# Re-planned attention pipeline: deeper lead, three score buffers, single-buffered weights and small PSUM pools, moved projections and prefetches

A Trainium2 kernel in Tile, reviewed for correctness before it was run.

## The reference

~~~python
import numpy as np
import jax
import jax.numpy as jnp
def _softmax(x, axis=-1):
    return jax.nn.softmax(x, axis=axis)
def _gelu(x):
    return jax.nn.gelu(x, approximate=True)
def _silu(x):
    return jax.nn.silu(x)
def _sigmoid(x):
    return jax.nn.sigmoid(x)
def _layernorm(x, axis=-1, eps=1e-05):
    m = jnp.mean(x, axis=axis, keepdims=True)
    v = jnp.var(x, axis=axis, keepdims=True)
    return (x - m) / jnp.sqrt(v + eps)
def _scatter_add(tgt, idx, src, axis=0):
    return tgt.at[idx].add(src)
def _segment_sum(src, seg, n):
    return jax.ops.segment_sum(src, seg, n)
kernel_name = 'mk_prb_d1_jaxref_r8_60bc6a'
def setup_inputs(seed: int=0):
    np.random.seed(seed)
    _w = jnp.asarray
    def _L0_attn_setup():
        import jax, jax.numpy as jnp
        import numpy as np
        H = 16
        D = 128
        key = jax.random.key(seed)
        k1, k2, k3 = jax.random.split(key, 3)
        B, S, dim = (2, 256, 256)
        x = jax.random.normal(k1, (B, S, dim), dtype=jnp.float32)
        Wqkv = jax.random.normal(k2, ((H + 2 * H) * D, dim), dtype=jnp.float32) * 0.02
        Wout = jax.random.normal(k3, (dim, H * D), dtype=jnp.float32) * 0.02
        return {'x': x, 'Wqkv': Wqkv, 'Wout': Wout}
    _L0_attn_in = _L0_attn_setup()
    def _L0_ffn_setup():
        import jax, jax.numpy as jnp
        import numpy as np
        EPS = 1e-08
        def _quantize(w):
            gamma = jnp.mean(jnp.abs(w))
            return jnp.clip(jnp.round(w / (gamma + EPS)), -1.0, 1.0)
        def _bitlinear(x, w):
            return jnp.matmul(x, _quantize(w).T)
        key = jax.random.key(seed)
        k1, k2, k3, k4 = jax.random.split(key, 4)
        d, h = (256, 704)
        x = jax.random.normal(k1, (4, 256, d), dtype=jnp.float32)
        w1 = jax.random.normal(k2, (h, d), dtype=jnp.float32)
        w2 = jax.random.normal(k3, (h, d), dtype=jnp.float32)
        w3 = jax.random.normal(k4, (d, h), dtype=jnp.float32)
        return {'x': x, 'w1': w1, 'w2': w2, 'w3': w3}
    _L0_ffn_in = _L0_ffn_setup()
    _d = {'L0_attn_x': _L0_attn_in['x'], 'L0_attn_Wqkv': _L0_attn_in['Wqkv'], 'L0_attn_Wout': _L0_attn_in['Wout'], 'L0_ffn_w1': _L0_ffn_in['w1'], 'L0_ffn_w2': _L0_ffn_in['w2'], 'L0_ffn_w3': _L0_ffn_in['w3']}
    _x0 = _d['L0_attn_x']
    _d['L0_attn_x'] = jax.random.normal(jax.random.fold_in(jax.random.key(seed), 1), (1, 2048, 256), dtype=_x0.dtype)
    del _x0
    return _d
def reference(L0_attn_x, L0_attn_Wqkv, L0_attn_Wout, L0_ffn_w1, L0_ffn_w2, L0_ffn_w3):
    def _L0_attn_ref(x, Wqkv, Wout):
        import jax, jax.numpy as jnp
        import numpy as np
        H = 16
        D = 128
        B, S, _ = x.shape
        qkv = jnp.einsum('bsd,ed->bse', x, Wqkv)
        qkv = qkv.reshape(B, S, 3 * H, D)
        q = qkv[:, :, :H]
        k = qkv[:, :, H:2 * H]
        v = qkv[:, :, 2 * H:]
        logits = jnp.einsum('bqhd,bkhd->bhqk', q, k) * D ** (-0.5)
        w = jax.nn.softmax(logits.astype(jnp.float32), axis=-1).astype(logits.dtype)
        out = jnp.einsum('bhqk,bkhd->bqhd', w, v).reshape(B, S, H * D)
        return jnp.einsum('bse,de->bsd', out, Wout)
    def _L0_ffn_ref(x, w1, w2, w3):
        import jax, jax.numpy as jnp
        import numpy as np
        EPS = 1e-08
        def _quantize(w):
            gamma = jnp.mean(jnp.abs(w))
            return jnp.clip(jnp.round(w / (gamma + EPS)), -1.0, 1.0)
        def _bitlinear(x, w):
            return jnp.matmul(x, _quantize(w).T)
        x1 = _bitlinear(x, w1)
        x2 = _bitlinear(x, w2)
        hidden = jax.nn.sigmoid(x1) * x2
        return _bitlinear(hidden, w3)
    x = L0_attn_x
    xn = _layernorm(x, axis=-1)
    x = x + _L0_attn_ref(xn, L0_attn_Wqkv, L0_attn_Wout) + _L0_ffn_ref(xn, L0_ffn_w1, L0_ffn_w2, L0_ffn_w3)
    return x
_drawn_inputs = setup_inputs
def setup_inputs(seed=0):
    import zlib
    import numpy as np
    out = dict(_drawn_inputs(seed))
    spreads = {}
    factors = {'L0_attn_Wqkv': 8.0, 'L0_attn_Wout': 8.0}
    for name, (base, spread) in spreads.items():
        noise = np.random.default_rng([zlib.crc32(name.encode()), seed]).standard_normal(out[name].shape)
        drawn = base * np.exp(spread * noise) if base else spread * noise
        out[name] = jnp.asarray(drawn.astype(out[name].dtype))
    for name, factor in factors.items():
        out[name] = (out[name] * factor).astype(out[name].dtype)
    return out
~~~

## The kernel before

This version passed the check below.

~~~python
from contextlib import ExitStack
import concourse.bass as bass
import concourse.tile as tile
from concourse import mybir
from concourse.masks import make_identity
from concourse._compat import with_exitstack
F32 = mybir.dt.float32
AF = mybir.ActivationFunctionType
ALU = mybir.AluOpType
AX = mybir.AxisListType
LN_EPS = 1e-05
Q_EPS = 1e-08
@with_exitstack
def layernorm_attention_bitffn_kernel(
    ctx: ExitStack,
    tc: tile.TileContext,
    x: bass.AP,
    wqkvT: bass.AP,
    woutT: bass.AP,
    w1T: bass.AP,
    w2T: bass.AP,
    w3T: bass.AP,
    out: bass.AP,
):
    nc = tc.nc
    P = 128
    S, DM = x.shape
    FF = w1T.shape[1]
    D = P
    HD = woutT.shape[0]
    H = HD // D
    KC = DM // P
    QB = 512
    NB = S // QB
    TB = QB // P
    NKT = S // P
    KQ = NKT // TB
    HALF = S // 2
    FC = -(-FF // P)
    G = 2
    SCALE = D ** -0.5
    LEAD = TB + 1
    const = ctx.enter_context(tc.tile_pool(name="const", bufs=1))
    wpool = ctx.enter_context(tc.tile_pool(name="wpool", bufs=2))
    kvpool = ctx.enter_context(tc.tile_pool(name="kvpool", bufs=2))
    small = ctx.enter_context(tc.tile_pool(name="small", bufs=4))
    ps_s = ctx.enter_context(tc.tile_pool(name="ps_s", bufs=2, space=bass.MemoryType.PSUM))
    ps_av = ctx.enter_context(tc.tile_pool(name="ps_av", bufs=2, space=bass.MemoryType.PSUM))
    ps_m = ctx.enter_context(tc.tile_pool(name="ps_m", bufs=2, space=bass.MemoryType.PSUM))
    ident = const.tile([P, P], F32, tag="ident", name="ident")
    make_identity(nc, ident)
    ys = [const.tile([P, TB, DM], F32, tag=f"y{c}", name=f"y{c}") for c in range(NB)]
    xnT = const.tile([P, KC, S], F32, tag="xnT", name="xnT")
    for c in range(NB):
        nc.sync.dma_start(
            ys[c], x[c * QB : (c + 1) * QB, :].rearrange("(t p) d -> p t d", p=P)
        )
    weights = {}
    def load_weights(g: int, what: str):
        if what == "o":
            w = wpool.tile([P, G, DM], F32, tag="wo", name=f"wo{g}")
            src = woutT[g * G * D : (g + 1) * G * D, :].rearrange("(h p) e -> p h e", p=P)
        else:
            w = wpool.tile([P, KC, G * D], F32, tag=f"w{what}", name=f"w{what}{g}")
            lo = "qkv".index(what) * HD + g * G * D
            src = wqkvT[:, lo : lo + G * D].rearrange("(c p) e -> p c e", p=P)
        nc.sync.dma_start(w, src)
        weights[g, what] = w
    kTs, qTs, vs = {}, {}, {}
    xnT_k = xnT.rearrange("p d (k j r) -> p d j k r", j=P // 32, r=32)
    def k_piece(h: int, c: int):
        if c == 0:
            kTs[h] = kvpool.tile([P, S], F32, tag="kT", name=f"kT{h}")
        w = weights[h // G, "k"]
        pm = ps_m.tile([P, QB], F32, tag="m", name=f"pk{h}_{c}")
        for d in range(KC):
            nc.tensor.matmul(
                pm, w[:, d, bass.ts(h % G, D)], xnT_k[:, d, c],
                start=(d == 0), stop=(d == KC - 1),
            )
        nc.scalar.copy(kTs[h][:, bass.ts(c, QB)], pm)
    def q_piece(h: int, c: int):
        w = weights[h // G, "q"]
        pm = ps_m.tile([P, QB], F32, tag="m", name=f"pq{h}_{c}")
        for d in range(KC):
            nc.tensor.matmul(
                pm, w[:, d, bass.ts(h % G, D)], xnT[:, d, bass.ts(c, QB)],
                start=(d == 0), stop=(d == KC - 1),
            )
        qT = kvpool.tile([P, QB], F32, tag="qT", name=f"qT{h}_{c}", bufs=NB + 1)
        nc.scalar.activation(qT, pm, AF.Copy, scale=SCALE)
        qTs[h, c] = qT
    def v_piece(g: int, i: int):
        w = weights[g, "v"]
        pm = ps_m.tile([P, 2, G * D], F32, tag="m", name=f"pv{g}_{i}")
        for j in range(2):
            for d in range(KC):
                nc.tensor.matmul(
                    pm[:, j, :], xnT[:, d, bass.ts(2 * i + j, P)], w[:, d, :],
                    start=(d == 0), stop=(d == KC - 1),
                )
        v = kvpool.tile([P, 2, G * D], F32, tag="v", name=f"v{g}_{i}", bufs=NKT // 2 + 4)
        nc.scalar.copy(v, pm)
        vs[g, i] = v
    NV = NKT // 2
    with tc.tile_pool(name="ffn", bufs=2) as fp, tc.tile_pool(name="ffw", bufs=1) as fw:
        w1s = fw.tile([P, KC, FF], F32, tag="w1", name="w1s")
        w2s = fw.tile([P, KC, FF], F32, tag="w2", name="w2s")
        w3s = fw.tile([P, FC, DM], F32, tag="w3", name="w3s")
        whole = FF // P
        rest = FF - whole * P
        for what in "vkqo":
            load_weights(0, what)
        nc.sync.dma_start(w1s, w1T.rearrange("(c p) f -> p c f", p=P))
        nc.sync.dma_start(w2s, w2T.rearrange("(c p) f -> p c f", p=P))
        if rest:
            nc.gpsimd.memset(w3s[:, whole, :], 0.0)
        nc.sync.dma_start(
            w3s[:, :whole, :], w3T[: whole * P, :].rearrange("(c p) e -> p c e", p=P)
        )
        if rest:
            nc.sync.dma_start(w3s[:rest, whole, :], w3T[whole * P :, :])
        for c in range(NB):
            y = ys[c]
            mv = small.tile([P, TB, 2], F32, tag="mv", name=f"mv{c}")
            for t in range(TB):
                st = small.tile([P, 6], F32, tag="st", name=f"st{c}_{t}")
                nc.vector.bn_stats(st, y[:, t, :])
                nc.vector.bn_aggr(mv[:, t, :], st)
            ve = small.tile([P, TB], F32, tag="ve", name=f"ve{c}")
            nc.vector.tensor_scalar(ve, mv[:, :, 1], LN_EPS, None, ALU.add)
            sd = small.tile([P, TB], F32, tag="sd", name=f"sd{c}")
            nc.scalar.activation(sd, ve, AF.Sqrt)
            r0 = small.tile([P, TB], F32, tag="r0", name=f"r0{c}")
            nc.vector.reciprocal(r0, sd)
            e0 = small.tile([P, TB], F32, tag="e0", name=f"e0{c}")
            nc.vector.tensor_tensor(e0, r0, r0, ALU.mult)
            nc.vector.tensor_tensor(e0, e0, ve, ALU.mult)
            nc.vector.tensor_scalar(e0, e0, -0.5, 1.5, ALU.mult, ALU.add)
            rstd = small.tile([P, TB], F32, tag="rstd", name=f"rstd{c}")
            nc.vector.tensor_tensor(rstd, r0, e0, ALU.mult)
            xn = fp.tile([P, TB, DM], F32, tag="xn", name=f"xn{c}")
            for t in range(TB):
                nc.vector.tensor_scalar(
                    xn[:, t, :], y[:, t, :], mv[:, t, 0:1], rstd[:, t : t + 1],
                    ALU.subtract, ALU.mult,
                )
            for d in range(KC):
                pt = ps_m.tile([P, QB], F32, tag="m", name=f"pxn{c}_{d}")
                for t in range(TB):
                    nc.tensor.transpose(pt[:, bass.ts(t, P)], xn[:, t, bass.ts(d, P)], ident)
                nc.scalar.copy(xnT[:, d, bass.ts(c, QB)], pt)
        asum = fw.tile([P, 3], F32, tag="asum", name="asum")
        for i, w in enumerate((w1s, w2s, w3s)):
            nc.vector.tensor_reduce(
                asum[:, i : i + 1], w.rearrange("p c f -> p (c f)"), AX.X, ALU.add,
                apply_absolute_value=True,
            )
        ones = fw.tile([P, P], F32, tag="ones", name="ones")
        nc.gpsimd.memset(ones, 1.0)
        pg = ps_m.tile([P, QB], F32, tag="m", name="pg")
        nc.tensor.matmul(pg[:, :3], ones, asum, start=True, stop=True)
        pos = fw.tile([P, 3], F32, tag="pos", name="pos")
        neg = fw.tile([P, 3], F32, tag="neg", name="neg")
        nc.vector.tensor_scalar(
            pos, pg[:, :3], 0.5 / (FF * DM), 0.5 * Q_EPS, ALU.mult, ALU.add
        )
        nc.vector.tensor_scalar(neg, pos, -1.0, None, ALU.mult)
        for i, w in enumerate((w1s, w2s, w3s)):
            wf = w.rearrange("p c f -> p (c f)")
            low = fp.tile([P, FC * DM], F32, tag="low", name=f"low{i}", bufs=1)
            lo = low[:, : wf.shape[1]]
            nc.vector.tensor_scalar(lo, wf, neg[:, i : i + 1], None, ALU.is_lt)
            nc.vector.scalar_tensor_tensor(
                wf, wf, pos[:, i : i + 1], lo, ALU.is_gt, ALU.subtract
            )
        for i in range(NV):
            v_piece(0, i)
        for c in range(NB):
            k_piece(0, c)
        for c in range(NB):
            q_piece(0, c)
        for c in range(NB):
            hid = fp.tile([P, FC, QB], F32, tag="hid", name=f"hid{c}")
            for f in range(FC):
                m = min(P, FF - f * P)
                ph = ps_s.tile([P, 2, QB], F32, tag="s", name=f"ph{c}_{f}")
                for j, w in enumerate((w1s, w2s)):
                    for d in range(KC):
                        nc.tensor.matmul(
                            ph[:m, j, :], w[:, d, f * P : f * P + m], xnT[:, d, bass.ts(c, QB)],
                            start=(d == 0), stop=(d == KC - 1),
                        )
                sg = fp.tile([P, QB], F32, tag="sg", name=f"sg{c}_{f}")
                nc.scalar.activation(sg[:m], ph[:m, 0, :], AF.Sigmoid)
                nc.vector.tensor_tensor(hid[:m, f, :], sg[:m], ph[:m, 1, :], ALU.mult)
            for u in range(TB // 2):
                po = ps_m.tile([P, 2, DM], F32, tag="m", name=f"pf{c}_{u}")
                for j in range(2):
                    t = 2 * u + j
                    for f in range(FC):
                        m = min(P, FF - f * P)
                        nc.tensor.matmul(
                            po[:, j, :], hid[:m, f, bass.ts(t, P)], w3s[:m, f, :],
                            start=(f == 0), stop=(f == FC - 1),
                        )
                nc.vector.tensor_tensor(
                    ys[c][:, 2 * u : 2 * u + 2, :], po, ys[c][:, 2 * u : 2 * u + 2, :], ALU.add
                )
    ppool = ctx.enter_context(tc.tile_pool(name="ppool", bufs=2))
    apool = ctx.enter_context(tc.tile_pool(name="apool", bufs=2))
    bounce = ctx.enter_context(tc.tile_pool(name="bounce", bufs=6, space=bass.MemoryType.DRAM))
    NQ = P // 32
    blocks = [(h, b) for h in range(H) for b in range(NB)]
    sums, rinvs, oTs, parts, pTs, avs = {}, {}, {}, {}, {}, {}
    def scores(v: int):
        n, t = divmod(v, TB)
        h, b = blocks[n]
        halves = []
        mx = small.tile([P, 2], F32, tag="mx", name=f"mx{v}")
        for i in range(2):
            s = ps_s.tile([P, HALF], F32, tag="s", name=f"s{v}_{i}")
            for j in range(HALF // QB):
                nc.tensor.matmul(
                    s[:, bass.ts(j, QB)], qTs[h, b][:, bass.ts(t, P)],
                    kTs[h][:, i * HALF + j * QB : i * HALF + (j + 1) * QB],
                    start=True, stop=True,
                )
            nc.vector.tensor_reduce(mx[:, i : i + 1], s, AX.X, ALU.max)
            halves.append(s)
        nm = small.tile([P, 1], F32, tag="nm", name=f"nm{v}")
        nc.vector.tensor_reduce(nm, mx, AX.X, ALU.max, negate=True)
        if t == 0:
            sums[n] = small.tile([P, TB, 2], F32, tag="sum", name=f"sum{n}")
        p = ppool.tile([P, S], F32, tag="p", name=f"p{v}")
        part = ppool.tile([P, NQ, S // NQ], F32, tag="part", name=f"part{v}")
        for i, s in enumerate(halves):
            nc.scalar.activation(
                p[:, bass.ts(i, HALF)], s, AF.Exp, bias=nm,
                accum_out=sums[n][:, t, i : i + 1],
            )
            row = bounce.tile([P, HALF], F32, tag="row", name=f"row{v}_{i}")
            nc.scalar.dma_start(row, p[:, bass.ts(i, HALF)])
            for j in range(NQ // 2):
                nc.sync.dma_start(
                    part[bass.ts(i * NQ // 2 + j, 32)],
                    row[:, bass.ts(j, S // NQ)].rearrange("(g r) x -> r g x", r=32),
                )
        parts[v] = part
        if t == TB - 1:
            ri = small.tile([P, TB], F32, tag="ri", name=f"ri{n}")
            nc.vector.tensor_tensor(ri, sums[n][:, :, 0], sums[n][:, :, 1], ALU.add)
            nc.vector.reciprocal(ri, ri)
            rinvs[n] = ri
    def transposed(v: int):
        n, t = divmod(v, TB)
        if t == 0:
            pTs[n] = apool.tile([P, TB, NQ, S // NQ], F32, tag="pT", name=f"pT{n}")
        part = parts.pop(v)
        for g in range(0, NQ, 2):
            nc.vector.transpose(pTs[n][:, t, g : g + 2], part[:, g : g + 2])
    def weighted(n: int, k: int):
        h, b = blocks[n]
        if k == 0:
            avs[n] = ps_av.tile([P, QB], F32, tag="av", name=f"av{n}")
        nc.tensor.matmul(
            avs[n], vs[h // G, k // 2][:, k % 2, bass.ts(h % G, D)],
            pTs[n].rearrange("p t g (k q) -> p (t g) k q", q=32)[:, :, k, :],
            start=(k == 0), stop=(k == NKT - 1),
        )
        if k == NKT - 1:
            oT = apool.tile([P, QB], F32, tag="oT", name=f"oT{n}")
            nc.scalar.copy(oT, avs.pop(n))
            oTs[n] = oT
    def projected(n: int, u: int):
        h, b = blocks[n]
        pm = ps_m.tile([P, 2, DM], F32, tag="m", name=f"po{n}_{u}")
        for j in range(2):
            nc.tensor.matmul(
                pm[:, j, :], oTs[n][:, bass.ts(2 * u + j, P)], weights[h // G, "o"][:, h % G, :],
                start=True, stop=True,
            )
        for j in range(2):
            t = 2 * u + j
            nc.vector.scalar_tensor_tensor(
                ys[b][:, t, :], pm[:, j, :], rinvs[n][:, t : t + 1], ys[b][:, t, :],
                ALU.mult, ALU.add,
            )
        if u == TB // 2 - 1 and h == H - 1:
            nc.sync.dma_start(
                out[b * QB : (b + 1) * QB, :].rearrange("(t p) d -> p t d", p=P), ys[b]
            )
    NBK = len(blocks)
    GB = G * NB
    V_AT = [(GB - 3, 0), (GB - 3, 2), (GB - 2, 0), (GB - 2, 2)] + [(GB - 1, t) for t in (1, 1, 2, 2)]
    with tc.manual_schedule():
        for u in range(-LEAD, NBK * TB):
            n, t = divmod(u, TB)
            v = u + LEAD
            if v < NBK * TB:
                scores(v)
            if u >= 0:
                for k in range(t * KQ, (t + 1) * KQ):
                    weighted(n, k)
            if 0 < v <= NBK * TB:
                transposed(v - 1)
            if u >= 0 and t < TB // 2 and n:
                projected(n - 1, t)
            if v < NBK * TB:
                nv, tv = divmod(v, TB)
                h, b = blocks[nv]
                if h + 1 < H and tv in (1, 3):
                    (k_piece if tv == 1 else q_piece)(h + 1, b)
                if v % (GB * TB) == 0 and (g := v // (GB * TB) + 1) < H // G:
                    load_weights(g, "k")
                    load_weights(g, "q")
            if u >= 0:
                g = n // GB + 1
                if g < H // G:
                    if u % (GB * TB) == TB:
                        load_weights(g, "v")
                        load_weights(g, "o")
                    for i, at in enumerate(V_AT):
                        if at == (n % GB, t):
                            v_piece(g, i)
        for u in range(TB // 2):
            projected(NBK - 1, u)
def kernel(**inputs):
    import numpy as _np
    import concourse.bacc as _bacc
    import concourse.tile as _tile
    from concourse import mybir as _mybir
    from concourse.bass_utils import run_bass_kernel_spmd as _run
    x = _np.asarray(inputs["L0_attn_x"])
    laid = {
        "x": x.reshape(x.shape[1:]),
        "wqkvT": _np.asarray(inputs["L0_attn_Wqkv"]).T,
        "woutT": _np.asarray(inputs["L0_attn_Wout"]).T,
        "w1T": _np.asarray(inputs["L0_ffn_w1"]).T,
        "w2T": _np.asarray(inputs["L0_ffn_w2"]).T,
        "w3T": _np.asarray(inputs["L0_ffn_w3"]).T,
    }
    nc = _bacc.Bacc("TRN2", target_bir_lowering=False, num_devices=1)
    arrays, args = {}, []
    for name, a in laid.items():
        a = _np.ascontiguousarray(a)
        arrays[f"in_{name}_dram"] = a
        args.append(
            nc.dram_tensor(
                f"in_{name}_dram", a.shape, _mybir.dt.from_np(a.dtype), kind="ExternalInput"
            ).ap()
        )
    args.append(
        nc.dram_tensor(
            "out_0_dram", laid["x"].shape, _mybir.dt.from_np(x.dtype), kind="ExternalOutput"
        ).ap()
    )
    with _tile.TileContext(nc) as tc:
        layernorm_attention_bitffn_kernel(tc, *args)
    r = _run(nc, [arrays], core_ids=[0])
    return r.results[0]["out_0_dram"].reshape(x.shape)
~~~

## The change

The change gives the score tiles a third two-bank PSUM buffer and pays for it by cutting the accumulator and general PSUM pools to one bank each. The lead grows to six steps, so each bounce through DRAM has two steps before its transpose. Group 0's value pieces and most of head 0's query pieces move from the prologue into the pipeline's fill steps, and the later pieces are spread one per step. The q, k and v weights drop to one buffer, with each load placed after the last use of the previous group, while the output weights keep two.

~~~diff
--- before.py
+++ after.py
@@ -38,16 +38,16 @@
     HALF = S // 2
     FC = -(-FF // P)
     G = 2
     SCALE = D ** -0.5
-    LEAD = TB + 1
+    LEAD = TB + 2
     const = ctx.enter_context(tc.tile_pool(name="const", bufs=1))
-    wpool = ctx.enter_context(tc.tile_pool(name="wpool", bufs=2))
+    wpool = ctx.enter_context(tc.tile_pool(name="wpool", bufs=1))
     kvpool = ctx.enter_context(tc.tile_pool(name="kvpool", bufs=2))
     small = ctx.enter_context(tc.tile_pool(name="small", bufs=4))
-    ps_s = ctx.enter_context(tc.tile_pool(name="ps_s", bufs=2, space=bass.MemoryType.PSUM))
-    ps_av = ctx.enter_context(tc.tile_pool(name="ps_av", bufs=2, space=bass.MemoryType.PSUM))
-    ps_m = ctx.enter_context(tc.tile_pool(name="ps_m", bufs=2, space=bass.MemoryType.PSUM))
+    ps_s = ctx.enter_context(tc.tile_pool(name="ps_s", bufs=3, space=bass.MemoryType.PSUM))
+    ps_av = ctx.enter_context(tc.tile_pool(name="ps_av", bufs=1, space=bass.MemoryType.PSUM))
+    ps_m = ctx.enter_context(tc.tile_pool(name="ps_m", bufs=1, space=bass.MemoryType.PSUM))
     ident = const.tile([P, P], F32, tag="ident", name="ident")
     make_identity(nc, ident)
     ys = [const.tile([P, TB, DM], F32, tag=f"y{c}", name=f"y{c}") for c in range(NB)]
     xnT = const.tile([P, KC, S], F32, tag="xnT", name="xnT")
@@ -57,9 +57,9 @@
         )
     weights = {}
     def load_weights(g: int, what: str):
         if what == "o":
-            w = wpool.tile([P, G, DM], F32, tag="wo", name=f"wo{g}")
+            w = wpool.tile([P, G, DM], F32, tag="wo", name=f"wo{g}", bufs=2)
             src = woutT[g * G * D : (g + 1) * G * D, :].rearrange("(h p) e -> p h e", p=P)
         else:
             w = wpool.tile([P, KC, G * D], F32, tag=f"w{what}", name=f"w{what}{g}")
             lo = "qkv".index(what) * HD + g * G * D
@@ -89,8 +89,9 @@
             )
         qT = kvpool.tile([P, QB], F32, tag="qT", name=f"qT{h}_{c}", bufs=NB + 1)
         nc.scalar.activation(qT, pm, AF.Copy, scale=SCALE)
         qTs[h, c] = qT
+    NV = NKT // 2
     def v_piece(g: int, i: int):
         w = weights[g, "v"]
         pm = ps_m.tile([P, 2, G * D], F32, tag="m", name=f"pv{g}_{i}")
         for j in range(2):
@@ -98,12 +99,11 @@
                 nc.tensor.matmul(
                     pm[:, j, :], xnT[:, d, bass.ts(2 * i + j, P)], w[:, d, :],
                     start=(d == 0), stop=(d == KC - 1),
                 )
-        v = kvpool.tile([P, 2, G * D], F32, tag="v", name=f"v{g}_{i}", bufs=NKT // 2 + 4)
+        v = kvpool.tile([P, 2, G * D], F32, tag="v", name=f"v{g}_{i}", bufs=2 * NV)
         nc.scalar.copy(v, pm)
         vs[g, i] = v
-    NV = NKT // 2
     with tc.tile_pool(name="ffn", bufs=2) as fp, tc.tile_pool(name="ffw", bufs=1) as fw:
         w1s = fw.tile([P, KC, FF], F32, tag="w1", name="w1s")
         w2s = fw.tile([P, KC, FF], F32, tag="w2", name="w2s")
         w3s = fw.tile([P, FC, DM], F32, tag="w3", name="w3s")
@@ -145,12 +145,12 @@
                     xn[:, t, :], y[:, t, :], mv[:, t, 0:1], rstd[:, t : t + 1],
                     ALU.subtract, ALU.mult,
                 )
             for d in range(KC):
-                pt = ps_m.tile([P, QB], F32, tag="m", name=f"pxn{c}_{d}")
+                pt = ps_s.tile([P, 2, QB], F32, tag="s", name=f"pxn{c}_{d}")
                 for t in range(TB):
-                    nc.tensor.transpose(pt[:, bass.ts(t, P)], xn[:, t, bass.ts(d, P)], ident)
-                nc.scalar.copy(xnT[:, d, bass.ts(c, QB)], pt)
+                    nc.tensor.transpose(pt[:, 0, bass.ts(t, P)], xn[:, t, bass.ts(d, P)], ident)
+                nc.scalar.copy(xnT[:, d, bass.ts(c, QB)], pt[:, 0])
         asum = fw.tile([P, 3], F32, tag="asum", name="asum")
         for i, w in enumerate((w1s, w2s, w3s)):
             nc.vector.tensor_reduce(
                 asum[:, i : i + 1], w.rearrange("p c f -> p (c f)"), AX.X, ALU.add,
@@ -173,14 +173,11 @@
             nc.vector.tensor_scalar(lo, wf, neg[:, i : i + 1], None, ALU.is_lt)
             nc.vector.scalar_tensor_tensor(
                 wf, wf, pos[:, i : i + 1], lo, ALU.is_gt, ALU.subtract
             )
-        for i in range(NV):
-            v_piece(0, i)
         for c in range(NB):
             k_piece(0, c)
-        for c in range(NB):
-            q_piece(0, c)
+        q_piece(0, 0)
         for c in range(NB):
             hid = fp.tile([P, FC, QB], F32, tag="hid", name=f"hid{c}")
             for f in range(FC):
                 m = min(P, FF - f * P)
@@ -194,9 +191,11 @@
                 sg = fp.tile([P, QB], F32, tag="sg", name=f"sg{c}_{f}")
                 nc.scalar.activation(sg[:m], ph[:m, 0, :], AF.Sigmoid)
                 nc.vector.tensor_tensor(hid[:m, f, :], sg[:m], ph[:m, 1, :], ALU.mult)
             for u in range(TB // 2):
-                po = ps_m.tile([P, 2, DM], F32, tag="m", name=f"pf{c}_{u}")
+                po = (ps_m, ps_av)[u % 2].tile(
+                    [P, 2, DM], F32, tag=("m", "av")[u % 2], name=f"pf{c}_{u}"
+                )
                 for j in range(2):
                     t = 2 * u + j
                     for f in range(FC):
                         m = min(P, FF - f * P)
@@ -231,28 +230,27 @@
         nm = small.tile([P, 1], F32, tag="nm", name=f"nm{v}")
         nc.vector.tensor_reduce(nm, mx, AX.X, ALU.max, negate=True)
         if t == 0:
             sums[n] = small.tile([P, TB, 2], F32, tag="sum", name=f"sum{n}")
-        p = ppool.tile([P, S], F32, tag="p", name=f"p{v}")
-        part = ppool.tile([P, NQ, S // NQ], F32, tag="part", name=f"part{v}")
+        part = ppool.tile([P, NQ, S // NQ], F32, tag="part", name=f"part{v}", bufs=3)
         for i, s in enumerate(halves):
+            p = ppool.tile([P, HALF], F32, tag="p", name=f"p{v}_{i}", bufs=3)
             nc.scalar.activation(
-                p[:, bass.ts(i, HALF)], s, AF.Exp, bias=nm,
-                accum_out=sums[n][:, t, i : i + 1],
+                p, s, AF.Exp, bias=nm, accum_out=sums[n][:, t, i : i + 1],
             )
             row = bounce.tile([P, HALF], F32, tag="row", name=f"row{v}_{i}")
-            nc.scalar.dma_start(row, p[:, bass.ts(i, HALF)])
+            nc.scalar.dma_start(row, p)
             for j in range(NQ // 2):
                 nc.sync.dma_start(
                     part[bass.ts(i * NQ // 2 + j, 32)],
                     row[:, bass.ts(j, S // NQ)].rearrange("(g r) x -> r g x", r=32),
                 )
         parts[v] = part
-        if t == TB - 1:
-            ri = small.tile([P, TB], F32, tag="ri", name=f"ri{n}")
-            nc.vector.tensor_tensor(ri, sums[n][:, :, 0], sums[n][:, :, 1], ALU.add)
-            nc.vector.reciprocal(ri, ri)
-            rinvs[n] = ri
+    def inverses(n: int):
+        ri = small.tile([P, TB], F32, tag="ri", name=f"ri{n}")
+        nc.vector.tensor_tensor(ri, sums[n][:, :, 0], sums[n][:, :, 1], ALU.add)
+        nc.vector.reciprocal(ri, ri)
+        rinvs[n] = ri
     def transposed(v: int):
         n, t = divmod(v, TB)
         if t == 0:
             pTs[n] = apool.tile([P, TB, NQ, S // NQ], F32, tag="pT", name=f"pT{n}")
@@ -268,9 +266,9 @@
             pTs[n].rearrange("p t g (k q) -> p (t g) k q", q=32)[:, :, k, :],
             start=(k == 0), stop=(k == NKT - 1),
         )
         if k == NKT - 1:
-            oT = apool.tile([P, QB], F32, tag="oT", name=f"oT{n}")
+            oT = apool.tile([P, QB], F32, tag="oT", name=f"oT{n}", bufs=1)
             nc.scalar.copy(oT, avs.pop(n))
             oTs[n] = oT
     def projected(n: int, u: int):
         h, b = blocks[n]
@@ -291,39 +289,51 @@
                 out[b * QB : (b + 1) * QB, :].rearrange("(t p) d -> p t d", p=P), ys[b]
             )
     NBK = len(blocks)
     GB = G * NB
-    V_AT = [(GB - 3, 0), (GB - 3, 2), (GB - 2, 0), (GB - 2, 2)] + [(GB - 1, t) for t in (1, 1, 2, 2)]
     with tc.manual_schedule():
         for u in range(-LEAD, NBK * TB):
             n, t = divmod(u, TB)
             v = u + LEAD
             if v < NBK * TB:
                 scores(v)
+                h, b = blocks[v // TB]
+            if u < 0:
+                if v < NB - 1:
+                    q_piece(0, v + 1)
+                for i in range(v * NV // (LEAD - 1), min(NV, (v + 1) * NV // (LEAD - 1))):
+                    v_piece(0, i)
+                if v == LEAD - 1 and H > G:
+                    load_weights(1, "v")
+                    load_weights(1, "o")
+            elif t == 0:
+                if n // GB + 1 < H // G:
+                    v_piece(n // GB + 1, n % GB)
+            elif t == 1:
+                if n:
+                    inverses(n - 1)
+                    projected(n - 1, 0)
+                if n % GB == GB - 1 and n // GB + 2 < H // G:
+                    load_weights(n // GB + 2, "v")
+                    load_weights(n // GB + 2, "o")
+            if v < NBK * TB and h + 1 < H:
+                if v % TB == 0:
+                    k_piece(h + 1, b)
+                elif v % TB == 1:
+                    q_piece(h + 1, b)
+                if h % G == 0 and b == NB - 1 and h // G + 1 < H // G:
+                    if v % TB == 2:
+                        load_weights(h // G + 1, "k")
+                    elif v % TB == 3:
+                        load_weights(h // G + 1, "q")
             if u >= 0:
                 for k in range(t * KQ, (t + 1) * KQ):
                     weighted(n, k)
-            if 0 < v <= NBK * TB:
-                transposed(v - 1)
-            if u >= 0 and t < TB // 2 and n:
-                projected(n - 1, t)
-            if v < NBK * TB:
-                nv, tv = divmod(v, TB)
-                h, b = blocks[nv]
-                if h + 1 < H and tv in (1, 3):
-                    (k_piece if tv == 1 else q_piece)(h + 1, b)
-                if v % (GB * TB) == 0 and (g := v // (GB * TB) + 1) < H // G:
-                    load_weights(g, "k")
-                    load_weights(g, "q")
-            if u >= 0:
-                g = n // GB + 1
-                if g < H // G:
-                    if u % (GB * TB) == TB:
-                        load_weights(g, "v")
-                        load_weights(g, "o")
-                    for i, at in enumerate(V_AT):
-                        if at == (n % GB, t):
-                            v_piece(g, i)
+            if v > 1 and v - 2 < NBK * TB:
+                transposed(v - 2)
+            if u >= 0 and t == 1 and n:
+                projected(n - 1, 1)
+        inverses(NBK - 1)
         for u in range(TB // 2):
             projected(NBK - 1, u)
 def kernel(**inputs):
     import numpy as _np
~~~

## The check

The check is the build for the chip, then a run in the instruction-level simulator with its race detector on. The run must end, and the outputs must be finite and agree with the reference within bounds. The ways it can end:

A. it passes
B. a data race: two accesses to the same memory (SBUF, PSUM or DRAM) that nothing orders, a PSUM bank conflict among them
C. a semaphore race: a wait that different increments can meet, or an increment or clear that is not ordered with a wait and can change what the wait sees
D. deadlock or hang: instructions wait on each other for ever, whether the build finds the cycle, the simulator stops, or the run times out
E. NaN or inf turns up in an output or on the way
F. wrong values: finite, but they differ from the reference by more than the check allows
G. a read of memory that was never written or still holds another tile's data, or an access out of bounds
H. the build refuses the kernel: no space, an operand or instruction that the hardware rules do not allow, or a check of the builder such as low-precision accumulation
I. the chip stops the program with an error

## The review, before the run

Constants: TB=4, NB=4, GB=8, NBK=64, LEAD=6, v=u+6. Inside `tc.manual_schedule()` each engine takes its instructions in written order, so a tile's first write is sure to get a slot if the slot's last reader stands earlier.

**Space.**
- PSUM: `ps_s` takes 3×2 banks, `ps_av` 1 and `ps_m` 1, which is 8 of 8.
- SBUF in the attention phase, in bytes per partition: const 33280, weights 10240, kvpool 59392, small about 1408, ppool 36864, apool 67584. The sum is about 208.8 kB against about 208 KiB (about 212,800 bytes), the usable SBUF size in the Trainium skill's SBUF page. It is tight but fits.

**Slots that close.**
- `part`, bufs=3: written in `scores(v)` and read by `transposed(v)` at step v+2. Three are live, and the fourth is written one step later.
- `pT`, bufs=2: `pTs[n]` starts at the end of u=4(n-1), and `pTs[n-2]` was last read at u=4(n-1)-1. `transposed(4n+3)` runs at u=4n-1, just before `weighted(n, 0)`.
- `av`, bufs=1, and `oT`, bufs=1: copied at u=4n+3. `oT` is read at u=4n+5 and rewritten at u=4n+7.
- `sum`, bufs=4: at most three are live before `inverses(n)` reads one.
- `v`, bufs=16: `v_piece(g+1, i)` replaces group g-1, which is already dead.
- `kT`, bufs=2: `k_piece(h+1, 0)` follows `scores(16h)`, after the last read of `kTs[h-1]`.
- `qT`, bufs=5: exactly five are live at `q_piece(h+1, b)`. The first-trip order q(0,2), q(1,0), q(0,3) needs slots taken from a free pool rather than strict rotation.
- `wk` and `wq`, bufs=1: k is last used at v=12 and loaded at v=14; q is last used at v=13 and loaded at v=15. Later groups keep this spacing.
- `wv`, bufs=1: `v_piece(1, 7)` is at u=28 and `load_weights(2, "v")` at u=29.
- Fill-phase v pieces: the range gives 0; 1,2; 3; 4,5; 6,7; none. All eight exist before u=0.

**Slot that does not close: `wo`, bufs=2.** `load_weights(0, "o")` is in the prologue and `load_weights(1, "o")` is at u=-1. The third load comes from `if n % GB == GB - 1 and n // GB + 2 < H // G`, at n=7, t=1, so u=29.

Block 7 is head 1, so `projected(7, ·)` reads `weights[0, "o"]`. It runs at n=8, t=1, which is u=33. `projected(6, 1)` also follows the load, at the end of u=29. `wo1` is first read at u=37. At u=29 both slots hold tiles that still have readers ahead, so `wo2` would need a third slot. The old code loaded at `u % (GB * TB) == TB`, which is u=36, after `projected(7, 1)` at u=33.

The stall cannot resolve itself even if the engines run apart:
1. SP waits at the `wo2` load, and the `part` DMAs of `scores(36)` (u=30) and later sit behind it on `nc.sync`.
2. `transposed(34)` and `transposed(35)` still run, because their parts were loaded before the load was reached.
3. `transposed(36)` at u=32 waits for `part36`, so VectorE stops.
4. At u=33 PE can run `projected(7, 0)` into the only `ps_m` bank. Its two `scalar_tensor_tensor` readers are behind `transposed(36)`.
5. `projected(7, 1)` needs that bank, so it never runs, `wo0` is never released and the `wo2` load never starts.

The cycle is SP → PE → VectorE → SP. A slot deadlock of this kind is found when the kernel is built. The same pattern would recur for groups 3 to 7.

**Rest.** The transposes into `pt[:, 0, …]` stay in one bank. `po` alternates between two one-bank pools. Softmax, normalization order and indices are unchanged. All sums are read after their four steps. No uninitialised read was found.

Least trusted: `load_weights(n // GB + 2, "o")` against `bufs=2`. The one escape is a scheduler that lets later SP DMAs pass the blocked load, which manual scheduling should forbid.

A 6, B 1, C 1, D 85, E 1, F 1, G 3, H 2, I 0.

Forecast: D.

## The result

The version deadlocked.

~~~text
DeadlockException: Deadlock detected!
Tile wo2_2036 (needed by I-2037, InstDMACopy from kernel.py::67) is waiting for a slot of tag 'wo' of pool 'wpool' (bufs=2); all of that tag's slots are held by wo0_105, wo1_883.
Tile po7_1_2198 (needed by I-2199, InstMatmult from kernel.py::277) is waiting for a slot of tag 'm' of pool 'ps_m' (bufs=1); all of that tag's slots are held by po7_0_2187.
If the tiles on a line above must be live at the same time, raise bufs= for their tag or give some of them another tag.
  line 368, in kernel: with _tile.TileContext(nc) as tc:
~~~

## The repair

A later version passed the same check. Against the failing version:

~~~diff
--- before.py
+++ after.py
@@ -304,7 +304,6 @@
                     v_piece(0, i)
                 if v == LEAD - 1 and H > G:
                     load_weights(1, "v")
-                    load_weights(1, "o")
             elif t == 0:
                 if n // GB + 1 < H // G:
                     v_piece(n // GB + 1, n % GB)
@@ -314,7 +313,9 @@
                     projected(n - 1, 0)
                 if n % GB == GB - 1 and n // GB + 2 < H // G:
                     load_weights(n // GB + 2, "v")
-                    load_weights(n // GB + 2, "o")
+            elif t == 2:
+                if n % GB == 1 and n // GB + 1 < H // G:
+                    load_weights(n // GB + 1, "o")
             if v < NBK * TB and h + 1 < H:
                 if v % TB == 0:
                     k_piece(h + 1, b)
~~~

## Which parts matter

Each of these was run through the same check:

- only the part of the repair at lines 317 to 317 (from `load_weights(n // GB + 2, "o")`) of the failing version: passed the check

## Why

The fault is the place of one load. `wo` has two slots: `tag="wo", name=f"wo{g}", bufs=2`. `load_weights(0, "o")` stands in the prologue. `load_weights(1, "o")` stands at `if v == LEAD - 1 and H > G`, which is v=5, u=-1. The third load, `load_weights(n // GB + 2, "o")`, is reached at n=7, t=1, which is u=29, with GB=8 and TB=4.

The reader of these weights runs one block late. Block 7 is head 1 and reads `weights[0, "o"]`. `projected(7, 0)` and `projected(7, 1)` both stand at n=8, t=1, which is u=33. `wo1` is first read by `projected(8, 0)` at u=37. So at u=29 `wo0` and `wo1` both have readers still to come in code order, and `wo2` needs a third slot. The message says this: `wo2` waits while "all of that tag's slots are held by wo0_105, wo1_883".

The stall becomes a cycle as follows, in code order:

1. `load_weights(2, "o")` is on `nc.sync` at u=29. The `part` loads of `scores(36)`, at u=30, are behind it on the same queue.
2. `transposed(36)`, at the end of u=32, needs `part36`. VectorE stops there.
3. At u=33 `projected(7, 0)` puts its matmuls into `po7_0`. Its two `scalar_tensor_tensor` readers are on VectorE after `transposed(36)`.
4. `projected(7, 1)`, at the end of u=33, needs the only `m` slot. The message names it: `po7_1` waits, and the slot is held by `po7_0`.
5. The matmuls of `po7_1` are the last readers of `wo0`, so `wo0` is never released and `wo2` is never written.

The blocked load in step 1 and steps 4 and 5 match the two waiters in the message; that the `part` loads queue behind the load comes from the code. The VectorE link in steps 2 and 3 is a wait for data, not for a slot. The message does not list it and it comes from the code.

The single `ps_m` slot closes the cycle. By the same trace, with two slots `po7_1` could run, release `wo0` and let the load go on (not run). The eight PSUM banks are all taken, so a second slot would have to come from another pool.

The repair moves the load to t=2 at `n % GB == 1`, for group `n // GB + 1`. `wo2` is then loaded at n=9, t=2, u=38, five steps after the last read of `wo0`. It is first read at u=69, when `projected(16, 0)` runs. `wo1` comes at n=1, t=2, u=6, well before u=37. This is a cure: at each load one of the two slots has no reader ahead of it. `ps_m` stays at one slot.

The part run decides which lines matter. Replacing only line 317 passed. In that run `load_weights(1, "o")` at u=-1 was still there, so by count group 1's weights were loaded twice and the first copy was never read. Removing that earlier line is therefore tidying. It must go together with the new load, because without either one `weights[1, "o"]` would never be set (not run).

Raising `bufs` to 3 for `wo`, as the message suggests, would cost 2048 bytes per partition and seems to fit the review's SBUF count (not run). The evidence does not show whether the later groups would have stalled the same way. By count they would, since the load and reader positions repeat every 32 steps.

## On a chip

Nothing reaches a chip, because the exception is raised while the kernel is built, at `with _tile.TileContext(nc) as tc:`. The same waits, if emitted, could never be satisfied; the Trainium skill's page "Debugging Trainium Hangs" lists an unsatisfiable set of dependencies or semaphore waits as a cause of kernel hangs, but no such program was run.

## The review in hindsight

The review chose the right letter and named `wo2` and the call, `projected(7, 1)`, whose tile `po7_1` the message later listed. The deciding step was to compare each weight load with the last reader of the tile whose slot it takes. For `wo` that gave the load at u=29 against `projected(7, ·)` at u=33, and "`wo2` would need a third slot". It also compared the old position, u=36.

It did not stop at a late slot. It followed the stall through SP, VectorE and PE, found that `po7_1` needs the only `ps_m` bank, and so showed why the wait never ends. That is the second line of the tool's message.

The one escape it left open, later SP DMAs passing the blocked load, did not happen. It did not ask whether the cycle needs `ps_m` at one slot, which by the trace above (not run) would have shown that two of the changes act together.

## What to carry to other kernels

When a load is moved earlier in a pipeline, count the step of the load against the step of the last reader of the tile that must give up its slot, separately for every tag. Two loads that stand side by side can have readers with different lags: here the old `wv` was last read at u=28, while the old `wo` was still read at u=33. Then follow what is queued behind the blocked load on the same engine. If the engine's order is fixed, as in `tc.manual_schedule()`, and the last reader of the held tile depends on that work, through data or through a pool with one slot, the delay becomes a deadlock.
